# A change to a kernel

A Trainium2 kernel in raw Bass. Each change is traced through the code before it is run; then its result is given, and at the end why.

## The inputs

From the reference program:

~~~python
kernel_name = 'mk_xattn_ffn_d1_seqx_r4_cf50e4'
~~~

The reference program's inputs, by name, type and shape:

~~~text
x: float32 [2, 1024, 256]
ctx_1024: float32 [2, 77, 256]
mask_1xSxS2_ff0: float32 [1, 1024, 77]
L0_xattn_kernel_q: float32 [256, 256]
L0_xattn_bias_q: float32 [256]
L0_xattn_kernel_k: float32 [256, 256]
L0_xattn_bias_k: float32 [256]
L0_xattn_kernel_v: float32 [256, 256]
L0_xattn_bias_v: float32 [256]
L0_ffn_gate_w: float32 [256, 32]
L0_ffn_shared_gate_w: float32 [256, 512]
L0_ffn_shared_up_w: float32 [256, 512]
L0_ffn_shared_down_w: float32 [512, 256]
L0_ffn_routed_gate_w: float32 [32, 256, 512]
L0_ffn_routed_up_w: float32 [32, 256, 512]
L0_ffn_routed_down_w: float32 [32, 512, 256]
~~~

## The kernel

This version passes the check below. Parts that the changes do not touch are left out, as marked.

~~~python
from contextlib import ExitStack
import concourse.bass as bass
from concourse import mybir
ALU = mybir.AluOpType
ACT = mybir.ActivationFunctionType
AX = mybir.AxisListType
F32 = mybir.dt.float32
BF16 = mybir.dt.bfloat16
I32 = mybir.dt.int32
U32 = mybir.dt.uint32
P = 128
def build_cross_attention_moe(nc, x, ctx_in, mask, wq, bq, wk, bk, wv, bv, gate_w,
                              sh_gate_w, sh_up_w, sh_down_w, ex_gate_w, ex_up_w, ex_down_w, out):
    B, S, D = x.shape
    KV = ctx_in.shape[1]
    NE = gate_w.shape[1]
    FF = sh_gate_w.shape[1]
    T = B * S
    NT = T // P
    NTB = S // P
    NU = NT // 2
    KD = D // P
    KF = FF // P
    GT = 512
    QUADS = 4
    LW = P // QUADS
    MAX_CHUNKS = NE + (T - NE) // LW
    STORE = 16
    SLOTS = (MAX_CHUNKS + STORE - 1) // STORE * STORE
    DQ = D // QUADS
    RING = 8
    SORTED_RING = 4
    EPS = 1e-5
    SCALE = float(D) ** -0.5
    LOG_LW = LW.bit_length() - 1
    assert D == 256 and KD == 2 and GT == 4 * P and NE % RING == 0 and FF == 512
    assert SLOTS < P
    x_t = x.rearrange("b s d -> (b s) d").rearrange("(i p) d -> p i d", p=P)
    out_t = out.rearrange("b s d -> (b s) d").rearrange("(i p) d -> p i d", p=P)
    sorted_rows = nc.dram_tensor("sorted_rows", [T, D], F32, kind="Internal").ap()
    sorted_t = sorted_rows.rearrange("(i p) d -> p i d", p=P)
    slot_rows = nc.dram_tensor("slot_rows", [SLOTS * LW, D], F32, kind="Internal").ap()
    slot_c = slot_rows.rearrange("(c t) (a d) -> c a t d", t=LW, a=QUADS)
    with ExitStack() as st:
        def sb(name, shape, dt=F32):
            return st.enter_context(nc.sbuf_tensor(name, shape, dt))
        def sem(name):
            return st.enter_context(nc.semaphore(name))
        bank = [st.enter_context(nc.psum_tensor(f"bank{i}", [P, 512], F32)) for i in range(8)]
        ident = sb("ident", [P, P])
        before = sb("before", [P, P], BF16)
# ... lines 52 to 59 left out
        taken = [0]
        def carve(parts, *shape):
            n = 1
            for s_ in shape:
                n *= s_
            a = taken[0]
            taken[0] += n
            assert taken[0] <= 2 * KF * GT
            view = h_place[0:parts, a:a + n]
            if len(shape) == 2:
                view = view.rearrange("p (a b) -> p a b", a=shape[0])
            return view
# ... lines 72 to 88 left out
        y_all = late[:, 0:SLOTS * DQ].rearrange("p (c d) -> p c d", c=SLOTS)
# ... lines 90 to 99 left out
        xsT = xs_flat[:].rearrange("p (k t) -> p k t", k=KD)
# ... lines 101 to 117 left out
        def xnT_of(g):
            return xnT_last if g == 3 else xnT_first[:, g]
# ... lines 120 to 127 left out
        pos_f = sb("pos_f", [P, NT])
        pos = sb("pos", [P, NT], I32)
        count_f = sb("count_f", [P, NE])
        chunk_i = sb("chunk_i", [P, NE], I32)
        chunk_f = sb("chunk_f", [P, NE])
        chunk_cum = sb("chunk_cum", [P, NE])
        adjust = sb("adjust", [P, NE])
        padding = sb("padding", [P, NE])
        slot_f = sb("slot_f", [P, NT])
        slot_i = sb("slot_i", [P, NT], I32)
        done_before = sb("done_before", [P, NE])
        begin_f = sb("begin_f", [P, 1])
        begin = sb("begin", [1, P], I32)
        chunk_first = sb("chunk_first", [1, NE], I32)
        block_n = sb("block_n", [1, 1], I32)
        chunk_end = sb("chunk_end", [1, NE], I32)
        shg = sb("shg", [P, KD, FF])
        shu = sb("shu", [P, KD, FF])
        shd = sb("shd", [P, KF, D])
        ring_gu = sb("ring_gu", [P, RING, 2, KD, FF])
        ring_d = sb("ring_d", [P, RING, KF, D])
        taken[0] = 0
        gated_s = carve(P, P)
        h_r = carve(P, P)
        hT = carve(P, P)
        x_c = sb("x_c", [P, KD, LW])
        y_t = xn
        sorted_pair = [sorted_own[:, 0:2], sorted_own[:, 2:4]] + [
            late[:, at + 2 * D * b:at + 2 * D * (b + 1)].rearrange("p (t d) -> p t d", t=2) for b in (0, 1)]
        x_in = [sem(f"x_in{g}") for g in range(4)]
        ctx_q_in = sem("ctx_q_in")
        k_bias_in = sem("k_bias_in")
# ... lines 160 to 162 left out
        shared_in = sem("shared_in")
        gu_in = [sem(f"gu_in{s}") for s in range(RING)]
        d_in = [sem(f"d_in{s}") for s in range(RING)]
        zeros_out = sem("zeros_out")
        scattered = sem("scattered")
# ... lines 168 to 205 left out
        xsT_ready = sem("xsT_ready")
        table_ready = sem("table_ready")
        sh_gu = sem("sh_gu")
        sh_tanh = sem("sh_tanh")
        sh_h = sem("sh_h")
        sh_down = sem("sh_down")
        residual_ready = sem("residual_ready")
        x1_part = sem("x1_part")
        x0_part = sem("x0_part")
        x1_used = sem("x1_used")
        begin_ready = sem("begin_ready")
        g_done = sem("g_done")
        u_done = sem("u_done")
        silu_done = sem("silu_done")
        h_ready = sem("h_ready")
        hT_ready = sem("hT_ready")
        down_done = sem("down_done")
        y_ready = sem("y_ready")
        sum_ready = sem("sum_ready")
        pool_waited = sem("pool_waited")
        PARTS = "p (t n) -> p t n"
        FLAT = "p a b -> p (a b)"
        FREE1 = 1
        EARLY_PARTS = {t: t - 7 for t in range(7, NU + 6)}
        LATE = len(EARLY_PARTS)
        def shared_banks(n):
            if n == 3 * KF:
                return bank[4], bank[5]
            return (bank[6], bank[7]) if n < 2 * KF or n % 2 else (bank[2], bank[3])
        def chunk_count(eng):
            return eng.value_load(chunk_end[0:1, NE - 1:NE], min_val=NE, max_val=MAX_CHUNKS)
        def block_count(eng):
            return eng.value_load(block_n[0:1, 0:1], min_val=(NE - 1) // STORE, max_val=(MAX_CHUNKS - 1) // STORE)
        block = st.enter_context(nc.Block())
        @block.sync
        def _(sp):
            def load_gate_up(e, s):
                sp.dma_start(ring_gu[:, s, 0], ex_gate_w[bass.ds(e, 1)].rearrange("a (k p) f -> p (a k) f", p=P)).then_inc(gu_in[s], 16)
                sp.dma_start(ring_gu[:, s, 1], ex_up_w[bass.ds(e, 1)].rearrange("a (k p) f -> p (a k) f", p=P)).then_inc(gu_in[s], 16)
            def load_down(e, s):
                sp.dma_start(ring_d[:, s], ex_down_w[bass.ds(e, 1)].rearrange("a (m p) d -> p (a m) d", p=P)).then_inc(d_in[s], 16)
            def load_rows(dst, src, done):
                sp.dma_start(dst, src.rearrange("(k p) d -> p k d", p=P)).then_inc(done, 16)
            def load_bias(dst, src, done):
                sp.dma_start(dst[:], src.rearrange("(a d) -> a d", a=1)).then_inc(done, 16)
            sp.dma_start(ctx_sb, ctx_in.rearrange("b k d -> k b d")).then_inc(ctx_q_in, 16)
            load_rows(wq_sb, wq, ctx_q_in)
            load_rows(wk_sb, wk, k_bias_in)
            load_bias(bk_row, bk, k_bias_in)
            load_bias(bq_row, bq, k_bias_in)
            sp.dma_start(x1[:, 0:4], x_t[:, 0:4]).then_inc(x_in[0], 16)
            load_rows(wv_sb, wv, v_in)
            load_bias(bv_row, bv, v_in)
            sp.dma_start(mask_sb, mask[0].rearrange("(i p) k -> p i k", p=P)).then_inc(mask_in, 16)
            for g in range(1, 4):
                sp.dma_start(x1[:, 4 * g:4 * g + 4], x_t[:, 4 * g:4 * g + 4]).then_inc(x_in[g], 16)
            sp.dma_start(gate_sb[:], gate_w.rearrange("(k p) e -> p k e", p=P)).then_inc(gate_in, 16)
            sp.dma_start(shg[:], sh_gate_w.rearrange("(k p) f -> p k f", p=P)).then_inc(shared_in, 16)
            sp.dma_start(shu[:], sh_up_w.rearrange("(k p) f -> p k f", p=P)).then_inc(shared_in, 16)
            sp.dma_start(shd[:], sh_down_w.rearrange("(m p) d -> p m d", p=P)).then_inc(shared_in, 16)
            for s in range(RING):
                load_gate_up(s, s)
                load_down(s, s)
            sp.wait_ge(consts, 9)
            sp.dma_start(slot_rows[NE * LW:].rearrange("(p r) d -> p r d", p=P),
                         zeros[:].to_broadcast([P, (SLOTS - NE) * LW // P, D])).then_inc(zeros_out, 16)
            sp.wait_ge(scattered, 16 * NT)
            sp.wait_ge(slot_ready, 2)
            for u in range(NU):
                b = u % SORTED_RING
                if u >= SORTED_RING:
                    sp.wait_ge(sortedT_done, u - SORTED_RING + 1)
                sp.dma_start(sorted_pair[b], sorted_t[:, 2 * u:2 * u + 2]).then_inc(sorted_in[b], 16)
            sp.wait_ge(table_ready, 2)
            with sp.Fori(0, NE // RING - 1) as it:
                for s in range(RING):
                    e = RING * it + s
                    end = sp.value_load(chunk_end[0:1, bass.ds(e, 1)], min_val=1, max_val=MAX_CHUNKS)
                    sp.wait_ge(u_done, end + FREE1)
                    load_gate_up(e + RING, s)
                    sp.wait_ge(down_done, end)
                    load_down(e + RING, s)
            for u in range(NU):
                sp.wait_ge(sum_ready, u + 1)
                sp.dma_start(out_t[:, 2 * u:2 * u + 2], x1[:, 2 * u:2 * u + 2]).then_inc(out_done, 16)
            sp.wait_ge(out_done, 16 * NU)
        @block.gpsimd
        def _(pool):
            steps = [0]
            def step(ins):
                steps[0] += 1
                ins.then_inc(pool_step, 1)
                pool.wait_ge(pool_step, steps[0])
            g_ = nc.gpsimd
            step(g_.memset(ident[:], 0.0))
            g_.affine_select(out=ident[:], in_=ident[:], compare_op=ALU.not_equal, fill=1.0, base=0,
                             pattern=[[-1, P]], channel_multiplier=1).then_inc(consts, 1)
            g_.memset(ones_row[:], 1.0).then_inc(consts, 1)
            g_.memset(power[:], -0.5).then_inc(consts, 1)
            g_.memset(zeros[:], 0.0).then_inc(consts, 1)
            pool.wait_ge(consts, 4)
            def rstd_1(g):
                a = 4 * g
                pool.wait_ge(ln1_stats, 4 * g + 4)
                step(g_.tensor_scalar(var1[:, a:a + 4], mv1[:, a:a + 4, 1], EPS, None, ALU.add))
                step(g_.tensor_tensor(rstd1[:, a:a + 4], var1[:, a:a + 4], power[:, 0:4], ALU.pow))
                step(g_.tensor_tensor(shift1[:, a:a + 4], mv1[:, a:a + 4, 0], rstd1[:, a:a + 4], ALU.mult))
                g_.tensor_scalar(shift1[:, a:a + 4], shift1[:, a:a + 4], -1.0, None, ALU.mult).then_inc(rstd1_ready, 1)
            rstd_1(0)
            rstd_1(1)
            g_.memset(ones_bf[:], 1.0).then_inc(consts, 1)
            step(g_.memset(before[:], 0.0))
            g_.affine_select(out=before[:], in_=before[:], compare_op=ALU.is_ge, fill=1.0, base=0,
# ... lines 319 to 321 left out
            g_.iota(iota_p[:], pattern=[[0, 1]], base=0, channel_multiplier=1,
                    allow_small_or_imprecise_dtypes=True).then_inc(consts, 1)
            g_.memset(ones_scan[:], 1.0).then_inc(consts, 1)
            rstd_1(2)
            rstd_1(3)
            def rstd_2(u):
                a = 2 * u
                pool.wait_ge(ln2_stats, 2 * u + 2)
                step(g_.tensor_scalar(var2[:, a:a + 2], mv2[:, a:a + 2, 1], EPS, None, ALU.add))
                g_.tensor_tensor(rstd2[:, a:a + 2], var2[:, a:a + 2], power[:, 0:2], ALU.pow).then_inc(rstd2_ready, 1)
            def scores(u):
                a = 2 * u
                pool.wait_ge(tanh_ready, u + 1)
                g_.tensor_scalar(score[:, a:a + 2], half_tanh[:, a:a + 2], 0.5, 0.5, ALU.mult, ALU.add).then_inc(score_ready, 1)
            for t in range(4, NU + 7):
                if 0 <= t - 4 < NU:
                    rstd_2(t - 4)
                if 0 <= t - 7 < NU:
                    scores(t - 7)
            pool.wait_ge(xs_ready, NT)
            pool.wait_ge(pos_ready, 1)
            for i in range(NT):
                g_.indirect_dma_start(
                    out=sorted_rows, out_offset=bass.IndirectOffsetOnAxis(ap=pos[:, i:i + 1], axis=0),
                    in_=xn[:, i, :], in_offset=None).then_inc(scattered, 16)
            pool.wait_ge(scattered, 16 * NT)
            g_.memset(xsT[:, :, T:T + LW], 0.0).then_inc(xsT_ready, 1)
            pool.wait_ge(table_ready, 2)
            pool.wait_ge(begin_ready, 1)
            pool.wait_ge(xsT_ready, NU + 1)
            n_chunks = chunk_count(pool)
            blocks = block_count(pool)
            with pool.Fori(0, n_chunks) as c:
                col = pool.value_load(begin[0:1, bass.ds(c, 1)], min_val=0, max_val=T)
                pool.wait_ge(x1_used, c + FREE1)
                g_.tensor_copy(x_c[:, 1], xsT[:, 1, bass.ds(col, LW)]).then_inc(x1_part, 1)
                pool.wait_ge(u_done, c + FREE1)
                g_.tensor_copy(x_c[:, 0], xsT[:, 0, bass.ds(col, LW)]).then_inc(x0_part, 1)
            pool.wait_ge(y_stored, QUADS * 16 * (blocks + 1))
            pool.sem_inc(pool_waited, 1)
            for i in range(NT):
                g_.indirect_dma_start(
                    out=y_t[:, i, :], out_offset=None, in_=slot_rows,
                    in_offset=bass.IndirectOffsetOnAxis(ap=slot_i[:, i:i + 1], axis=0)).then_inc(y_in[i // 2], 16)
        @block.vector
        def _(dve):
            v = nc.vector
            steps = [0]
            def step(ins):
                steps[0] += 1
                ins.then_inc(dve_step, 1)
                dve.wait_ge(dve_step, steps[0])
            def layer_stats(u, stats, mv, done):
                a = 2 * u
                steps[0] += 1
                v.bn_stats(stats[:, a], x1[:, a]).then_inc(dve_step, 1)
                step(v.bn_stats(stats[:, a + 1], x1[:, a + 1]))
                for i in (a, a + 1):
                    v.bn_aggr(mv[:, i], stats[:, i]).then_inc(done, 1)
            def stage_mask(u):
                a = 2 * u
                dve.wait_ge(logits_ready, u + 1)
                c = 2 * (u % 3)
                if u >= 3:
                    dve.wait_ge(probsT_done, u - 2)
                step(v.tensor_tensor(probs[:, c:c + 2], bank[1][:, 0:2 * KV].rearrange(PARTS, t=2),
                                     mask_b[:, a // NTB, a % NTB:a % NTB + 2], ALU.add))
                v.tensor_reduce(nmax[:, a:a + 2], probs[:, c:c + 2], AX.X, ALU.max, negate=True).then_inc(scores_ready, 1)
            def stage_x1(u):
                a = 2 * u
                dve.wait_ge(probs_ready, 2 * u + 2)
                step(v.reciprocal(rsum[:, a:a + 2], psum_p[:, a:a + 2]))
                dve.wait_ge(av_ready, u + 1)
                dve.wait_ge(xn_ready, 2 * u + 2)
                for j in (0, 1):
                    v.scalar_tensor_tensor(out=x1[:, a + j], in0=bank[3][:, j * D:(j + 1) * D],
                                           scalar=rsum[:, a + j:a + j + 1], in1=x1[:, a + j],
                                           op0=ALU.mult, op1=ALU.add).then_inc(x1_ready, 1)
                dve.wait_ge(x1_ready, 2 * u + 2)
                layer_stats(u, stats2, mv2, ln2_stats)
            def stage_xn2(u):
                a = 2 * u
                dve.wait_ge(rstd2_ready, u + 1)
                dve.wait_ge(normT_done, u + 1)
                for i in (a, a + 1):
                    v.tensor_scalar(xn[:, i], x1[:, i], mv2[:, i, 0:1], rstd2[:, i:i + 1],
                                    ALU.subtract, ALU.mult).then_inc(xn2_ready, 1)
            def stage_top(u):
                a = 2 * u
                dve.wait_ge(gate_ready, u + 1)
                for j in (0, 1):
                    g = bank[5][:, j * NE:(j + 1) * NE]
                    step(v.max(top8[:, a + j], g))
                    v.max_index(idx8[:, a + j], top8[:, a + j], g).then_inc(top_ready, 1)
            def shared_h(n):
                h = h_s[:, n // KF % 2, n % KF]
                g, u = shared_banks(n)
                dve.wait_ge(sh_tanh, n + 1)
                step(v.scalar_tensor_tensor(out=h, in0=h, scalar=1.0, in1=g[:], op0=ALU.add, op1=ALU.mult))
                v.scalar_tensor_tensor(out=h, in0=h, scalar=0.5, in1=u[:], op0=ALU.mult, op1=ALU.mult).then_inc(sh_h, 1)
            def shared_residual(w):
                dve.wait_ge(sh_down, w + 1)
                rows = x1[:, 2 * w:2 * w + 2]
                v.tensor_tensor(rows, bank[4 + w % 2][:].rearrange(PARTS, t=2), rows, ALU.add).then_inc(residual_ready, 1)
            dve.wait_ge(prep_pe, 1)
            v.tensor_copy(ctxT.rearrange("p k n -> p (k n)"), bank[6][:, 0:KD * B * KV]).then_inc(prep_dve, 1)
# ... lines 428 to 435 left out
            for b in range(B):
                v.tensor_tensor(mask_b[:, b], mask_sb,
                                bias_k[:, b * KV:(b + 1) * KV].rearrange("p (a k) -> p a k", a=1).to_broadcast([P, NTB, KV]),
                                ALU.add).then_inc(prep_dve, 1)
            for u in range(2, 4):
                dve.wait_ge(x_in[u // 2], 16)
# ... lines 442 to 479 left out
            step(v.tensor_scalar(chunk_i[:], chunk_i[:], LOG_LW, None, ALU.arith_shift_right))
            step(v.tensor_copy(chunk_f[:], chunk_i[:]))
            steps[0] += 1
            v.tensor_tensor_scan(chunk_cum[:], ones_scan[:, 0:NE], chunk_f[:], 0.0, ALU.mult, ALU.add).then_inc(dve_step, 1)
            step(v.scalar_tensor_tensor(out=padding[:], in0=chunk_f[:], scalar=float(LW), in1=count_f[:],
                                        op0=ALU.mult, op1=ALU.subtract))
            step(v.tensor_tensor_scan(adjust[:], ones_scan[:, 0:NE], padding[:], 0.0, ALU.mult, ALU.add))
            step(v.tensor_tensor(adjust[:], adjust[:], padding[:], ALU.subtract))
            step(v.tensor_tensor(place, onehot[:],
                                 adjust[:].rearrange("p (a e) -> p a e", a=1).to_broadcast([P, NT, NE]), ALU.mult))
            step(v.tensor_reduce(slot_f[:], place, AX.X, ALU.add))
            step(v.tensor_tensor(slot_f[:], slot_f[:], pos_f[:], ALU.add))
            v.tensor_copy(slot_i[:], slot_f[:]).then_inc(slot_ready, 1)
            step(v.tensor_scalar(done_before[:], chunk_cum[:], iota_p[:], None, ALU.is_le))
            step(v.tensor_tensor(done_before[:], done_before[:], padding[:], ALU.mult))
            step(v.tensor_reduce(begin_f[:], done_before[:], AX.X, ALU.add))
            v.scalar_tensor_tensor(out=begin_f[:], in0=iota_p[:], scalar=float(LW), in1=begin_f[:],
                                   op0=ALU.mult, op1=ALU.subtract).then_inc(slot_ready, 1)
            step(v.tensor_scalar(block_n[:], chunk_cum[0:1, NE - 1:NE], -1.0, None, ALU.add))
            step(v.tensor_scalar(block_n[:], block_n[:], STORE.bit_length() - 1, None, ALU.arith_shift_right))
            v.tensor_copy(chunk_end[:], chunk_cum[0:1]).then_inc(table_ready, 1)
            v.tensor_tensor(chunk_first[:], chunk_cum[0:1], chunk_f[0:1], ALU.subtract).then_inc(table_ready, 1)
            shared_residual(0)
            shared_residual(1)
            for n in range(LATE, 3 * KF):
                shared_h(n)
            for w in range(2, NU - 2):
                shared_residual(w)
            dve.wait_ge(begin_done, 1)
            v.tensor_scalar(begin[:], bank[1][0:1, 0:P], float(T), None, ALU.min).then_inc(begin_ready, 1)
            def gated(c):
                dve.wait_ge(silu_done, c + 1 + FREE1)
                dve.wait_ge(u_done, c + 1 + FREE1)
                v.tensor_tensor(h_r, gated_s, bank[1][:, 0:P], ALU.mult).then_inc(h_ready, 1)
            def turn_h(c):
                dve.wait_ge(h_ready, c + 1 + FREE1)
                v.transpose(hT, h_r).then_inc(hT_ready, 1)
            def take_y(c):
                v.tensor_copy(y_all[:, bass.ds(c, 1)].rearrange("p c d -> p (c d)"), bank[2][:, 0:DQ]).then_inc(y_ready, 1)
            n_chunks = chunk_count(dve)
            shared_h(3 * KF)
            gated(0)
            turn_h(0)
            with dve.Fori(1, n_chunks) as c:
                dve.wait_ge(hT_ready, c)
                gated(c)
                dve.wait_ge(down_done, c)
                turn_h(c)
                take_y(c - 1)
            dve.wait_ge(down_done, n_chunks)
            take_y(n_chunks - 1)
            for n in range(3 * KF + 1, 4 * KF):
                shared_h(n)
            for u in range(NU):
                if u >= NU - 2:
                    shared_residual(u)
                    dve.wait_ge(residual_ready, u + 1)
                dve.wait_ge(y_in[u], 32)
                v.tensor_tensor(x1[:, 2 * u:2 * u + 2], x1[:, 2 * u:2 * u + 2], y_t[:, 2 * u:2 * u + 2], ALU.add).then_inc(sum_ready, 1)
        @block.scalar
        def _(act):
            a_ = nc.scalar
            act.wait_ge(prep_pe, 2)
            a_.copy(wqT.rearrange("p k n -> p (k n)"), bank[7][:]).then_inc(prep_act, 1)
            act.wait_ge(prep_pe, 3)
            a_.copy(bq_wide.rearrange("p k n -> p (k n)"), bank[4][:, 0:KD * P]).then_inc(prep_act, 1)
            def normalise(u):
                act.wait_ge(rstd1_ready, u // 2 + 1)
                for i in (0, 1):
                    n = 2 * u + i
                    a_.activation(xn[:, n], x1[:, n], ACT.Identity, bias=shift1[:, n:n + 1],
                                  scale=rstd1[:, n:n + 1]).then_inc(xn_ready, 1)
            def keep_normT(u):
                act.wait_ge(normT_done, u + 1)
                if u >= 2:
                    act.wait_ge(logits_ready, u - 1)
                a_.copy(pairT[:, u % 2].rearrange("p j k c -> p (j k c)"), bank[0][:]).then_inc(pairT_ready, 1)
            def exponentials(u):
                act.wait_ge(scores_ready, u + 1)
                for i in (2 * u, 2 * u + 1):
                    p_i = probs[:, 2 * (u % 3) + i % 2]
                    a_.activation(p_i, p_i, ACT.Exp, bias=nmax[:, i:i + 1],
                                  accum_out=psum_p[:, i:i + 1]).then_inc(probs_ready, 1)
            def keep_probsT(u):
                act.wait_ge(probsT_done, u + 1)
                if u >= 2:
                    act.wait_ge(av_ready, u - 1)
                a_.copy(pT[:, u % 2].rearrange("p j c -> p (j c)"), bank[2][0:KV, 0:2 * P]).then_inc(pT_ready, 1)
            def keep_norm2T(u):
                act.wait_ge(norm2T_done, u + 1)
                a_.copy(xnT_of(u // 2)[:, :, 2 * P * (u % 2):2 * P * (u % 2 + 1)].rearrange("p k (j c) -> p j k c", j=2),
                        bank[4][:].rearrange("p (j k c) -> p j k c", j=2, k=KD)).then_inc(xnT_ready, 1)
            def top_tanh(u):
                act.wait_ge(top_ready, 2 * u + 2)
                a_.activation(half_tanh[:, 2 * u:2 * u + 2], top8[:, 2 * u:2 * u + 2, 0], ACT.Tanh,
                              scale=0.5).then_inc(tanh_ready, 1)
            act.wait_ge(prep_pe, 6)
            a_.mul(qk[:].rearrange("p k n -> p (k n)"), bank[2][:, 0:KD * B * KV], SCALE).then_inc(prep_act, 1)
            normalise(0)
            act.wait_ge(prep_pe, 7)
            a_.copy(v_sb[:].rearrange("p k n -> p (k n)"), bank[3][0:KV, 0:B * D]).then_inc(prep_act, 1)
            def scaled(u):
                act.wait_ge(score_ready, u + 1)
                act.wait_ge(norm2T_done, u + 1)
                for n in (2 * u, 2 * u + 1):
                    a_.activation(xn[:, n], xn[:, n], ACT.Copy, scale=score[:, n:n + 1]).then_inc(xs_ready, 1)
            def shared_tanh(n):
                act.wait_ge(sh_gu, n + 1)
                if n % KF == 0 and n >= 2 * KF:
                    act.wait_ge(sh_down, 2 * (n // KF - 2) + 2)
                a_.activation(h_s[:, n // KF % 2, n % KF], shared_banks(n)[0][:], ACT.Tanh, scale=0.5).then_inc(sh_tanh, 1)
            for t in range(1, NU + 8):
                if 0 <= t - 3 < NU:
# ... lines 593 to 606 left out
                    shared_tanh(EARLY_PARTS[t])
            for n in range(LATE, 3 * KF):
                shared_tanh(n)
            act.wait_ge(xsT_ready, 1)
            for u in range(NU):
                act.wait_ge(sortedT_done, u + 1)
                a_.copy(xsT[:, :, 2 * P * u:2 * P * (u + 1)].rearrange("p k (j c) -> p j k c", j=2),
                        bank[6 + u % 2][:].rearrange("p (j k c) -> p j k c", j=2, k=KD)).then_inc(xsT_ready, 1)
            def silu(c):
                act.wait_ge(g_done, c + 1)
                act.wait_ge(h_ready, c + FREE1)
                a_.activation(gated_s, bank[0][:, 0:P], ACT.Silu).then_inc(silu_done, 1)
            def store_y(b, a):
                act.dma_start(slot_c[bass.ds(STORE * b, STORE), a].rearrange("c t d -> t c d"),
                              y_all[a * LW:(a + 1) * LW, bass.ds(STORE * b, STORE)]).then_inc(y_stored, 16)
            act.wait_ge(table_ready, 2)
            n_chunks = chunk_count(act)
            blocks = block_count(act)
            shared_tanh(3 * KF)
            act.wait_ge(zeros_out, 16)
            for j in range(STORE):
                silu(j)
            with act.Fori(1, blocks) as b:
                for j in range(STORE):
                    silu(STORE * b + j)
                    if j == 2:
                        act.wait_ge(y_ready, STORE * b + FREE1)
                    if j % 4 == 2:
                        store_y(b - 1, j // 4)
            with act.Fori(STORE * blocks, n_chunks) as c:
                silu(c)
            act.wait_ge(y_ready, STORE * blocks + FREE1)
            for a in range(QUADS):
                store_y(blocks - 1, a)
            act.wait_ge(y_ready, n_chunks + FREE1)
            for a in range(QUADS):
                store_y(blocks, a)
            for n in range(3 * KF + 1, 4 * KF):
                shared_tanh(n)
        @block.tensor
        def _(pe):
            te = nc.tensor
            for credit in (y_ready, silu_done, h_ready, x1_used, u_done):
                pe.sem_inc(credit, FREE1)
            pe.wait_ge(consts, 3)
            pe.wait_ge(ctx_q_in, 16 * 2)
            for k in range(KD):
                for b in range(B):
                    c = (k * B + b) * KV
                    ins = te.transpose(bank[6][:, c:c + KV], ctx_sb[:, b, k * P:(k + 1) * P], ident[0:KV, 0:KV])
            ins.then_inc(prep_pe, 1)
            for dk in range(KD):
                for ik in range(KD):
                    ins = te.transpose(bank[7][:, dk * D + ik * P:dk * D + (ik + 1) * P],
                                       wq_sb[:, ik, dk * P:(dk + 1) * P], ident[:])
            ins.then_inc(prep_pe, 1)
            pe.wait_ge(k_bias_in, 16 * 3)
            for dk in range(KD):
                ins = te.matmul(bank[4][:, dk * P:(dk + 1) * P], bq_row[:, dk * P:(dk + 1) * P],
                                ones_row[:, 0:P], start=True, stop=True)
            ins.then_inc(prep_pe, 1)
# ... lines 668 to 691 left out
            def transpose_pair(dst, src, a, done):
                for j in (0, 1):
                    for k in range(KD):
                        c = (j * KD + k) * P
                        ins = te.transpose(dst[:, c:c + P], src[:, a + j, k * P:(k + 1) * P], ident[:])
                ins.then_inc(done, 1)
            def norm_transposes(u):
                pe.wait_ge(xn_ready, 2 * u + 2)
                if u:
                    pe.wait_ge(pairT_ready, u)
                transpose_pair(bank[0], xn, 2 * u, normT_done)
            def logits(u):
                pe.wait_ge(pairT_ready, u + 1)
                if u:
                    pe.wait_ge(scores_ready, u)
                b = 2 * u // NTB
                for j in (0, 1):
                    for k in range(KD):
                        for h in (0, 1):
                            r = slice(h * 64, h * 64 + 64)
                            ins = te.matmul(bank[1][r, j * KV:(j + 1) * KV], pairT[:, u % 2, j, k, r],
                                            qk[:, k, b * KV:(b + 1) * KV], start=(k == 0), stop=(k == KD - 1))
                ins.then_inc(logits_ready, 1)
            def probs_transposes(u):
                pe.wait_ge(probs_ready, 2 * u + 2)
                if u:
                    pe.wait_ge(pT_ready, u)
                for j in (0, 1):
                    ins = te.transpose(bank[2][0:KV, j * P:(j + 1) * P], probs[:, 2 * (u % 3) + j], ident[:])
                ins.then_inc(probsT_done, 1)
            def attend(u):
                pe.wait_ge(pT_ready, u + 1)
                if u:
                    pe.wait_ge(x1_ready, 2 * u)
                for j in (0, 1):
                    ins = te.matmul(bank[3][:, j * D:(j + 1) * D], pT[:, u % 2, j], v_sb[:, 2 * u // NTB],
                                    start=True, stop=True)
                ins.then_inc(av_ready, 1)
            def norm2_transposes(u):
                pe.wait_ge(xn2_ready, 2 * u + 2)
                if u:
                    pe.wait_ge(xnT_ready, u)
                transpose_pair(bank[4], xn, 2 * u, norm2T_done)
            def gates(u):
                pe.wait_ge(xnT_ready, u + 1)
                if u:
                    pe.wait_ge(top_ready, 2 * u)
                for j in (0, 1):
                    for k in range(KD):
                        for h in range(4):
                            c = (2 * (u % 2) + j) * P + h * 32
                            ins = te.matmul(bank[5][h * 32:h * 32 + 32, j * NE:(j + 1) * NE], xnT_of(u // 2)[:, k, c:c + 32],
                                            gate_sb[:, k], start=(k == 0), stop=(k == KD - 1))
                ins.then_inc(gate_ready, 1)
            pe.wait_ge(prep_act, 4)
            pe.wait_ge(prep_dve, 4)
            def shared_up(n):
                g, m = n // KF, n % KF
                if 1 <= n < 2 * KF:
                    pe.wait_ge(sh_h, n)
                elif n > 2 * KF:
                    pe.wait_ge(sh_h, n - 1)
                pe.wait_ge(xnT_ready, 2 * g + 2)
                for w, dst in zip((shg, shu), shared_banks(n)):
                    for k in range(KD):
                        ins = te.matmul(dst[:], w[:, k, m * P:(m + 1) * P], xnT_of(g)[:, k],
                                        start=(k == 0), stop=(k == KD - 1))
                ins.then_inc(sh_gu, 1)
            def shared_down(w):
                pe.wait_ge(sh_h, KF * (w // 2 + 1))
                if w >= 2:
                    pe.wait_ge(residual_ready, w - 1)
                for j in (0, 1):
                    c = (2 * (w % 2) + j) * P
                    for m in range(KF):
                        ins = te.matmul(bank[4 + w % 2][:, j * D:(j + 1) * D], h_s[:, w // 2 % 2, m, c:c + P],
                                        shd[:, m], start=(m == 0), stop=(m == KF - 1))
                ins.then_inc(sh_down, 1)
# ... lines 770 to 790 left out
            te.matmul(bank[0][:], before[:], onehot[:].rearrange("p i e -> p (i e)"), start=True, stop=True)
            te.matmul(bank[1][:], ones_bf[:], onehot[:].rearrange("p i e -> p (i e)"), start=True, stop=True).then_inc(ranks_ready, 1)
            shared_down(0)
            shared_down(1)
# ... lines 795 to 799 left out
            def sorted_transposes(u):
                b = u % SORTED_RING
                pe.wait_ge(sorted_in[b], 16 * (u // SORTED_RING + 1))
                if u >= 2:
                    pe.wait_ge(xsT_ready, u)
                transpose_pair(bank[6 + u % 2], sorted_pair[b], 0, sortedT_done)
            for u in range(SORTED_RING):
                sorted_transposes(u)
            shared_down(5)
            pe.wait_ge(slot_ready, 2)
            te.matmul(bank[1][0:1, 0:P], begin_f[:], ident[:], start=True, stop=True).then_inc(begin_done, 1)
            for u in range(SORTED_RING, NU):
                sorted_transposes(u)
            pe.wait_ge(residual_ready, NU - 2)
            shared_up(3 * KF)
            def gate_up(c, s):
                def part(w, k):
                    columns = ring_gu[:, s, w, k].rearrange("p (b q f) -> p q b f", q=QUADS, f=LW)
                    for q in range(QUADS):
                        ins = te.matmul(bank[w][q * LW:(q + 1) * LW, 0:P].rearrange("p (b f) -> p b f", f=LW),
                                        x_c[:, k], columns[:, q], start=(k == 1), stop=(k == 0))
                    return ins
                pe.wait_ge(x1_part, c + 1)
                pe.wait_ge(silu_done, c + FREE1)
                part(0, 1)
                pe.wait_ge(h_ready, c + FREE1)
                part(1, 1).then_inc(x1_used, 1)
                pe.wait_ge(x0_part, c + 1)
                part(0, 0).then_inc(g_done, 1)
                part(1, 0).then_inc(u_done, 1)
            def down_of(n, s):
                pe.wait_ge(hT_ready, n)
                pe.wait_ge(y_ready, n)
                for m in range(KF):
                    for a in range(QUADS):
                        ins = te.matmul(bank[2][a * LW:(a + 1) * LW, 0:DQ], hT[:, m * LW:(m + 1) * LW],
                                        ring_d[:, s, m, a * DQ:(a + 1) * DQ],
                                        start=(m == 0), stop=(m == KF - 1))
                ins.then_inc(down_done, 1)
            pe.wait_ge(table_ready, 2)
            n_chunks = chunk_count(pe)
            with pe.Fori(0, NE // RING) as it:
                for s in range(RING):
                    e = RING * it + s
                    if s == 0:
                        c0 = pe.value_load(chunk_first[0:1, bass.ds(e, 1)], min_val=0, max_val=MAX_CHUNKS - 1)
                    pe.wait_ge(gu_in[s], 32 * it + 32)
                    gate_up(c0, s)
                    end = pe.value_load(chunk_end[0:1, bass.ds(e, 1)], min_val=1, max_val=MAX_CHUNKS)
                    if s:
                        down_of(c0, s - 1)
                    else:
                        with pe.If(it > 0):
                            down_of(c0, RING - 1)
                    pe.wait_ge(d_in[s], 16 * it + 16)
                    with pe.If(c0 + 1 < end):
                        with pe.Fori(c0 + 1, end) as c:
                            gate_up(c, s)
                            down_of(c, s)
                        pe.nop()
                    c0 = end
            down_of(n_chunks, RING - 1)
            shared_up(3 * KF + 1)
            pe.wait_ge(y_ready, n_chunks + FREE1)
            shared_up(3 * KF + 2)
            shared_up(3 * KF + 3)
            shared_down(6)
            shared_down(7)
    return nc
_INS = ["x", "ctx_1024", "mask_1xSxS2_ff0", "L0_xattn_kernel_q", "L0_xattn_bias_q", "L0_xattn_kernel_k",
        "L0_xattn_bias_k", "L0_xattn_kernel_v", "L0_xattn_bias_v", "L0_ffn_gate_w",
        "L0_ffn_shared_gate_w", "L0_ffn_shared_up_w", "L0_ffn_shared_down_w",
        "L0_ffn_routed_gate_w", "L0_ffn_routed_up_w", "L0_ffn_routed_down_w"]
def kernel(**inputs):
    import numpy as _np
    import concourse.bacc as _bacc
    from concourse import mybir as _mybir
    from concourse.bass_utils import run_bass_kernel_spmd as _run
    nc = _bacc.Bacc("TRN2", target_bir_lowering=False, num_devices=1)
    arrays, args = {}, []
    for name in _INS:
        a = _np.ascontiguousarray(inputs[name])
        arrays[f"in_{name}_dram"] = a
        args.append(nc.dram_tensor(f"in_{name}_dram", a.shape, _mybir.dt.from_np(a.dtype), kind="ExternalInput").ap())
    shape = inputs["x"].shape
    args.append(nc.dram_tensor("out_0_dram", shape, _mybir.dt.float32, kind="ExternalOutput").ap())
# ... lines 886 to 889 left out
~~~

## The check

Each version is built for the chip and then run in the instruction-level simulator with its race detector on. The run must end, and the outputs must be finite and agree with the reference within bounds. A version can fail by a data race, a semaphore race, a deadlock, NaN or inf, wrong values, a read of memory that it has not written, or a refusal by the build. The simulator fills memory that was never written with NaN and refuses most reads of bytes that still belong to an earlier tile. The race detector takes semaphore waits and drains, with what follows from them, as order. Queue order serves between TensorE's matmuls and transposes, except in the row-tile case below; on another engine it does not order a compute instruction's write after an earlier compute instruction's read, whatever the distance. It also counts as data races, when nothing orders them, two engines on one PSUM bank and 32-partition quadrant, reads included; two matmuls from different row tiles of one tiling mode into one bank and quadrant; and two Pool instructions in which different Q7 cores both read or both write the same 16 partitions, the cores being counted from each operand's start partition. A wait on an engine's compute instruction covers its earlier compute instructions. Most reads of SBUF or PSUM bytes last written under another tensor's name are refused, padding included.

## Change 1, to the kernel above

~~~diff
--- before.py
+++ after.py
@@ -1,3 +1,4 @@
+import functools
 from contextlib import ExitStack
 import concourse.bass as bass
 from concourse import mybir
@@ -28,12 +29,14 @@
     STORE = 16
     SLOTS = (MAX_CHUNKS + STORE - 1) // STORE * STORE
     DQ = D // QUADS
-    RING = 8
+    RING = 6
+    ROUNDS = NE // RING
+    REST = NE % RING
     SORTED_RING = 4
     EPS = 1e-5
     SCALE = float(D) ** -0.5
     LOG_LW = LW.bit_length() - 1
-    assert D == 256 and KD == 2 and GT == 4 * P and NE % RING == 0 and FF == 512
+    assert D == 256 and KD == 2 and GT == 4 * P and REST > 0 and FF == 512
     assert SLOTS < P
     x_t = x.rearrange("b s d -> (b s) d").rearrange("(i p) d -> p i d", p=P)
     out_t = out.rearrange("b s d -> (b s) d").rearrange("(i p) d -> p i d", p=P)
@@ -138,7 +141,8 @@
         done_before = sb("done_before", [P, NE])
         begin_f = sb("begin_f", [P, 1])
         begin = sb("begin", [1, P], I32)
-        chunk_first = sb("chunk_first", [1, NE], I32)
+        turn_first = sb("turn_first", [1, NE], I32)
+        turn_end = sb("turn_end", [1, NE], I32)
         block_n = sb("block_n", [1, 1], I32)
         chunk_end = sb("chunk_end", [1, NE], I32)
         shg = sb("shg", [P, KD, FF])
@@ -147,7 +151,7 @@
         ring_gu = sb("ring_gu", [P, RING, 2, KD, FF])
         ring_d = sb("ring_d", [P, RING, KF, D])
         taken[0] = 0
-        gated_s = carve(P, P)
+        g_silu = carve(P, P)
         h_r = carve(P, P)
         hT = carve(P, P)
         x_c = sb("x_c", [P, KD, LW])
@@ -212,10 +216,9 @@
         residual_ready = sem("residual_ready")
         x1_part = sem("x1_part")
         x0_part = sem("x0_part")
-        x1_used = sem("x1_used")
+        x0_used = sem("x0_used")
         begin_ready = sem("begin_ready")
-        g_done = sem("g_done")
-        u_done = sem("u_done")
+        gu_done = sem("gu_done")
         silu_done = sem("silu_done")
         h_ready = sem("h_ready")
         hT_ready = sem("hT_ready")
@@ -226,6 +229,7 @@
         PARTS = "p (t n) -> p t n"
         FLAT = "p a b -> p (a b)"
         FREE1 = 1
+        FREE2 = 2
         EARLY_PARTS = {t: t - 7 for t in range(7, NU + 6)}
         LATE = len(EARLY_PARTS)
         def shared_banks(n):
@@ -276,15 +280,18 @@
                 if u >= SORTED_RING:
                     sp.wait_ge(sortedT_done, u - SORTED_RING + 1)
                 sp.dma_start(sorted_pair[b], sorted_t[:, 2 * u:2 * u + 2]).then_inc(sorted_in[b], 16)
-            sp.wait_ge(table_ready, 2)
-            with sp.Fori(0, NE // RING - 1) as it:
+            sp.wait_ge(table_ready, 3)
+            def refill(e, s):
+                end = sp.value_load(chunk_end[0:1, bass.ds(e, 1)], min_val=1, max_val=MAX_CHUNKS)
+                sp.wait_ge(gu_done, end + FREE1)
+                load_gate_up(e + RING, s)
+                sp.wait_ge(down_done, end)
+                load_down(e + RING, s)
+            with sp.Fori(0, ROUNDS - 1) as it:
                 for s in range(RING):
-                    e = RING * it + s
-                    end = sp.value_load(chunk_end[0:1, bass.ds(e, 1)], min_val=1, max_val=MAX_CHUNKS)
-                    sp.wait_ge(u_done, end + FREE1)
-                    load_gate_up(e + RING, s)
-                    sp.wait_ge(down_done, end)
-                    load_down(e + RING, s)
+                    refill(RING * it + s, s)
+            for s in range(REST):
+                refill(RING * (ROUNDS - 1) + s, s)
             for u in range(NU):
                 sp.wait_ge(sum_ready, u + 1)
                 sp.dma_start(out_t[:, 2 * u:2 * u + 2], x1[:, 2 * u:2 * u + 2]).then_inc(out_done, 16)
@@ -346,17 +353,17 @@
                     in_=xn[:, i, :], in_offset=None).then_inc(scattered, 16)
             pool.wait_ge(scattered, 16 * NT)
             g_.memset(xsT[:, :, T:T + LW], 0.0).then_inc(xsT_ready, 1)
-            pool.wait_ge(table_ready, 2)
+            pool.wait_ge(table_ready, 3)
             pool.wait_ge(begin_ready, 1)
             pool.wait_ge(xsT_ready, NU + 1)
             n_chunks = chunk_count(pool)
             blocks = block_count(pool)
             with pool.Fori(0, n_chunks) as c:
                 col = pool.value_load(begin[0:1, bass.ds(c, 1)], min_val=0, max_val=T)
-                pool.wait_ge(x1_used, c + FREE1)
+                pool.wait_ge(x0_used, c + FREE1)
+                g_.tensor_copy(x_c[:, 0], xsT[:, 0, bass.ds(col, LW)]).then_inc(x0_part, 1)
+                pool.wait_ge(gu_done, c + FREE1)
                 g_.tensor_copy(x_c[:, 1], xsT[:, 1, bass.ds(col, LW)]).then_inc(x1_part, 1)
-                pool.wait_ge(u_done, c + FREE1)
-                g_.tensor_copy(x_c[:, 0], xsT[:, 0, bass.ds(col, LW)]).then_inc(x0_part, 1)
             pool.wait_ge(y_stored, QUADS * 16 * (blocks + 1))
             pool.sem_inc(pool_waited, 1)
             for i in range(NT):
@@ -498,7 +505,9 @@
             step(v.tensor_scalar(block_n[:], chunk_cum[0:1, NE - 1:NE], -1.0, None, ALU.add))
             step(v.tensor_scalar(block_n[:], block_n[:], STORE.bit_length() - 1, None, ALU.arith_shift_right))
             v.tensor_copy(chunk_end[:], chunk_cum[0:1]).then_inc(table_ready, 1)
-            v.tensor_tensor(chunk_first[:], chunk_cum[0:1], chunk_f[0:1], ALU.subtract).then_inc(table_ready, 1)
+            v.tensor_scalar(turn_end[:], chunk_cum[0:1], 1.0, None, ALU.add).then_inc(table_ready, 1)
+            v.scalar_tensor_tensor(out=turn_first[:], in0=chunk_cum[0:1], scalar=1.0, in1=chunk_f[0:1],
+                                   op0=ALU.add, op1=ALU.subtract).then_inc(table_ready, 1)
             shared_residual(0)
             shared_residual(1)
             for n in range(LATE, 3 * KF):
@@ -508,26 +517,20 @@
             dve.wait_ge(begin_done, 1)
             v.tensor_scalar(begin[:], bank[1][0:1, 0:P], float(T), None, ALU.min).then_inc(begin_ready, 1)
             def gated(c):
-                dve.wait_ge(silu_done, c + 1 + FREE1)
-                dve.wait_ge(u_done, c + 1 + FREE1)
-                v.tensor_tensor(h_r, gated_s, bank[1][:, 0:P], ALU.mult).then_inc(h_ready, 1)
+                dve.wait_ge(silu_done, c + 1)
+                dve.wait_ge(hT_ready, c + FREE1)
+                v.tensor_tensor(h_r, g_silu, bank[0][:, P:2 * P], ALU.mult).then_inc(h_ready, 1)
             def turn_h(c):
                 dve.wait_ge(h_ready, c + 1 + FREE1)
                 v.transpose(hT, h_r).then_inc(hT_ready, 1)
-            def take_y(c):
-                v.tensor_copy(y_all[:, bass.ds(c, 1)].rearrange("p c d -> p (c d)"), bank[2][:, 0:DQ]).then_inc(y_ready, 1)
             n_chunks = chunk_count(dve)
             shared_h(3 * KF)
             gated(0)
             turn_h(0)
             with dve.Fori(1, n_chunks) as c:
-                dve.wait_ge(hT_ready, c)
                 gated(c)
                 dve.wait_ge(down_done, c)
                 turn_h(c)
-                take_y(c - 1)
-            dve.wait_ge(down_done, n_chunks)
-            take_y(n_chunks - 1)
             for n in range(3 * KF + 1, 4 * KF):
                 shared_h(n)
             for u in range(NU):
@@ -613,32 +616,40 @@
                 a_.copy(xsT[:, :, 2 * P * u:2 * P * (u + 1)].rearrange("p k (j c) -> p j k c", j=2),
                         bank[6 + u % 2][:].rearrange("p (j k c) -> p j k c", j=2, k=KD)).then_inc(xsT_ready, 1)
             def silu(c):
-                act.wait_ge(g_done, c + 1)
+                act.wait_ge(gu_done, c + 1 + FREE1)
                 act.wait_ge(h_ready, c + FREE1)
-                a_.activation(gated_s, bank[0][:, 0:P], ACT.Silu).then_inc(silu_done, 1)
+                a_.activation(g_silu, bank[0][:, 0:P], ACT.Silu).then_inc(silu_done, 1)
+            def take_y(c):
+                act.wait_ge(down_done, c + 1)
+                a_.copy(y_all[:, bass.ds(c, 1)].rearrange("p c d -> p (c d)"), bank[2][:, 0:DQ]).then_inc(y_ready, 1)
             def store_y(b, a):
                 act.dma_start(slot_c[bass.ds(STORE * b, STORE), a].rearrange("c t d -> t c d"),
                               y_all[a * LW:(a + 1) * LW, bass.ds(STORE * b, STORE)]).then_inc(y_stored, 16)
-            act.wait_ge(table_ready, 2)
+            act.wait_ge(table_ready, 3)
             n_chunks = chunk_count(act)
             blocks = block_count(act)
             shared_tanh(3 * KF)
             act.wait_ge(zeros_out, 16)
             for j in range(STORE):
                 silu(j)
+                if j:
+                    take_y(j - 1)
             with act.Fori(1, blocks) as b:
                 for j in range(STORE):
                     silu(STORE * b + j)
+                    take_y(STORE * b + j - 1)
                     if j == 2:
-                        act.wait_ge(y_ready, STORE * b + FREE1)
+                        act.wait_ge(y_ready, STORE * b + FREE2)
                     if j % 4 == 2:
                         store_y(b - 1, j // 4)
             with act.Fori(STORE * blocks, n_chunks) as c:
                 silu(c)
-            act.wait_ge(y_ready, STORE * blocks + FREE1)
+                take_y(c - 1)
+            take_y(n_chunks - 1)
+            act.wait_ge(y_ready, STORE * blocks + FREE2)
             for a in range(QUADS):
                 store_y(blocks - 1, a)
-            act.wait_ge(y_ready, n_chunks + FREE1)
+            act.wait_ge(y_ready, n_chunks + FREE2)
             for a in range(QUADS):
                 store_y(blocks, a)
             for n in range(3 * KF + 1, 4 * KF):
@@ -646,7 +657,7 @@
         @block.tensor
         def _(pe):
             te = nc.tensor
-            for credit in (y_ready, silu_done, h_ready, x1_used, u_done):
+            for credit in (y_ready, y_ready, h_ready, hT_ready, x0_used, gu_done):
                 pe.sem_inc(credit, FREE1)
             pe.wait_ge(consts, 3)
             pe.wait_ge(ctx_q_in, 16 * 2)
@@ -812,55 +823,55 @@
                 sorted_transposes(u)
             pe.wait_ge(residual_ready, NU - 2)
             shared_up(3 * KF)
-            def gate_up(c, s):
-                def part(w, k):
-                    columns = ring_gu[:, s, w, k].rearrange("p (b q f) -> p q b f", q=QUADS, f=LW)
+            def gate_up(w, s):
+                columns = ring_gu[:, s].rearrange("p w k (m q f) -> p k q w m f", q=QUADS, f=LW)
+                def part(k):
                     for q in range(QUADS):
-                        ins = te.matmul(bank[w][q * LW:(q + 1) * LW, 0:P].rearrange("p (b f) -> p b f", f=LW),
-                                        x_c[:, k], columns[:, q], start=(k == 1), stop=(k == 0))
+                        ins = te.matmul(bank[0][q * LW:(q + 1) * LW, 0:2 * P].rearrange("p (w m f) -> p w m f", w=2, f=LW),
+                                        x_c[:, k], columns[:, k, q], start=(k == 0), stop=(k == KD - 1))
                     return ins
-                pe.wait_ge(x1_part, c + 1)
-                pe.wait_ge(silu_done, c + FREE1)
-                part(0, 1)
-                pe.wait_ge(h_ready, c + FREE1)
-                part(1, 1).then_inc(x1_used, 1)
-                pe.wait_ge(x0_part, c + 1)
-                part(0, 0).then_inc(g_done, 1)
-                part(1, 0).then_inc(u_done, 1)
-            def down_of(n, s):
-                pe.wait_ge(hT_ready, n)
-                pe.wait_ge(y_ready, n)
+                pe.wait_ge(x0_part, w)
+                pe.wait_ge(h_ready, w)
+                part(0).then_inc(x0_used, 1)
+                pe.wait_ge(x1_part, w)
+                part(1).then_inc(gu_done, 1)
+            def down_of(w, s):
+                pe.wait_ge(hT_ready, w)
+                pe.wait_ge(y_ready, w)
                 for m in range(KF):
                     for a in range(QUADS):
                         ins = te.matmul(bank[2][a * LW:(a + 1) * LW, 0:DQ], hT[:, m * LW:(m + 1) * LW],
                                         ring_d[:, s, m, a * DQ:(a + 1) * DQ],
                                         start=(m == 0), stop=(m == KF - 1))
                 ins.then_inc(down_done, 1)
-            pe.wait_ge(table_ready, 2)
+            pe.wait_ge(table_ready, 3)
             n_chunks = chunk_count(pe)
-            with pe.Fori(0, NE // RING) as it:
+            def expert(w, e, s, down_before):
+                gate_up(w, s)
+                end = pe.value_load(turn_end[0:1, bass.ds(e, 1)], min_val=2, max_val=MAX_CHUNKS + 1)
+                down_before(w)
+                pe.wait_ge(d_in[s], 16 * (e // RING if isinstance(e, int) else it) + 16)
+                with pe.If(w + 1 < end):
+                    with pe.Fori(w + 1, end) as more:
+                        gate_up(more, s)
+                        down_of(more, s)
+                    pe.nop()
+                return end
+            def after_first_round(w):
+                with pe.If(it > 0):
+                    down_of(w, RING - 1)
+            with pe.Fori(0, ROUNDS) as it:
+                w = pe.value_load(turn_first[0:1, bass.ds(RING * it, 1)], min_val=1, max_val=MAX_CHUNKS)
                 for s in range(RING):
-                    e = RING * it + s
-                    if s == 0:
-                        c0 = pe.value_load(chunk_first[0:1, bass.ds(e, 1)], min_val=0, max_val=MAX_CHUNKS - 1)
                     pe.wait_ge(gu_in[s], 32 * it + 32)
-                    gate_up(c0, s)
-                    end = pe.value_load(chunk_end[0:1, bass.ds(e, 1)], min_val=1, max_val=MAX_CHUNKS)
-                    if s:
-                        down_of(c0, s - 1)
-                    else:
-                        with pe.If(it > 0):
-                            down_of(c0, RING - 1)
-                    pe.wait_ge(d_in[s], 16 * it + 16)
-                    with pe.If(c0 + 1 < end):
-                        with pe.Fori(c0 + 1, end) as c:
-                            gate_up(c, s)
-                            down_of(c, s)
-                        pe.nop()
-                    c0 = end
-            down_of(n_chunks, RING - 1)
+                    w = expert(w, RING * it + s, s, after_first_round if s == 0 else functools.partial(down_of, s=s - 1))
+            w = pe.value_load(turn_first[0:1, RING * ROUNDS:RING * ROUNDS + 1], min_val=1, max_val=MAX_CHUNKS)
+            for s in range(REST):
+                pe.wait_ge(gu_in[s], 32 * ROUNDS + 32)
+                w = expert(w, RING * ROUNDS + s, s, functools.partial(down_of, s=s - 1 if s else RING - 1))
+            down_of(n_chunks + 1, REST - 1)
             shared_up(3 * KF + 1)
-            pe.wait_ge(y_ready, n_chunks + FREE1)
+            pe.wait_ge(y_ready, n_chunks + FREE2)
             shared_up(3 * KF + 2)
             shared_up(3 * KF + 3)
             shared_down(6)
~~~

### Trace

1. The hunks, in order.
 - `RING` goes 8→6; `ROUNDS = NE // RING` and `REST = NE % RING` are new; the assert now wants `REST > 0`.
 - `chunk_first` becomes `turn_first` and `turn_end`, [1, NE] I32.
 - `gated_s` is renamed `g_silu`, same carve.
 - Semaphores: `x1_used`→`x0_used`; `g_done` and `u_done`→`gu_done`; `FREE2` is new.
 - SP: `refill`, a loop of `ROUNDS - 1` and a tail of `REST`; `table_ready` wait 3.
 - Pool: copies `x_c[:, 0]` first, then `x_c[:, 1]`.
 - DVE: three `table_ready` increments; `gated` reads `bank[0][:, P:2 * P]`; `take_y` leaves.
 - ACT: gains `take_y` on bank 2; waits use `FREE2`.
 - PE: credits change; gate and up share bank 0; turns `w` count from 1; `expert` and the tail are new.

2. Sizes. `x_in` covers 4 groups of 4 tiles, so NT = 16, T = 2048, NU = 8. `onehot` fills one 512-column bank as `p (i e)`, consistent with NE = 32. Then MAX_CHUNKS = 32 + 2016/32 = 95, SLOTS = 96, ROUNDS = 5, REST = 2. The assert holds. SBUF shrinks by two ring slots of 8 + 4 KiB and grows by 128 bytes per partition, so space is no question.

3. Ring coverage. Initial loads put experts 0 to 5 in slots 0 to 5. The SP loop has `it` = 0..3 and loads 6..29; the tail calls `refill(24 + s, s)` and loads 30 and 31 into slots 0 and 1. PE runs rounds 0..4 for experts 0..29, then the tail for 30 and 31. The tail waits `gu_in[s]` ≥ 32·5 + 32 = 192, and slots 0 and 1 get 6 loads of 32 = 192. `d_in` in the tail: `e` is an int, 30 // 6 = 5, so 96 against 6·16 = 96. Inside the loop `e` is an expression and `it` is used: 16 to 80, equal to the loads. Each wait is for the full sum issued so far, so no partial DMA count can meet it.

4. Could a refill overwrite a slot in use? `sp.wait_ge(gu_done, end + FREE1)` with one credit means all gate/up of chunks below `end` are done; `down_done` has no credit and `end` counts the finished downs. Both cover the slot's last reader.

5. New tables. `turn_end` = cum + 1; `turn_first` = cum + 1 − own count, which is first chunk + 1. Both come from `chunk_cum` and `chunk_f`, ordered earlier by `step`; fp32 in, int32 out like the old `chunk_first`. All printed waiters ask for 3, equal to the three increments. DVE reads `chunk_end` after later `step` waits of `shared_h`. Limits: `turn_first` ≤ 95, `turn_end` ≤ 96.

6. PE turns, chunk c = w − 1. First trip: w = 1, `gate_up(1, 0)`, no down because `it > 0` is false; `end` = turn_end[0]. If expert 0 has two chunks, end = 3, 2 < 3 and `more` = 2: gate/up of chunk 1, then `down_of(2, 0)` for chunk 0, slot 0. Next w = 3 with slot 1: gate/up of chunk 2, `down_of(3, s=0)` for chunk 1. At a round start s = 0 the down uses slot 5. The tail's s = 0 uses slot 5, s = 1 slot 0; the last call `down_of(n_chunks + 1, 1)` is expert 31 in slot 1. Each down's `d_in` was waited in its own expert. `turn_first[30]` is reloaded after the loop, so no loop-local register leaks out.

7. Does `down_of(w)` wait enough? It takes chunk w − 2. `hT_ready` ≥ w with one credit means turn_h(0..w−2) done. `y_ready` ≥ w with two credits (listed twice in the credit tuple) means w − 2 `take_y`, chunks 0..w−3, so bank 2 is free. At w = 2 the credits alone meet `y_ready`; at n + 1 take_y(n−2) is needed.

8. Gate/up layout. `columns[:, k, q]` is [p, 2, 4, 32] with steps 1024, 128, 1; the output is 256 contiguous columns of bank 0 on quadrant q. Three free dims fit the 4-D operand layout that the Trainium skill's SBUF page gives, and 256 ≤ 512. Column w·128 + m·32 + f on partition q·32 + t holds feature m·128 + q·32 + f. The DVE 32×32 transpose gives hT[q·32 + f, m·32 + t], matching `ring_d`'s `(m p)`.

9. Do two accumulations in one bank clear each other? Per quadrant, one matmul with `start` at k = 0 covers gate and up together, then k = 1 adds to both. As the Trainium skill's PSUM page states, the clear reaches bank × written quadrants only; the other q values write other quadrants. There is a single group per quadrant.

10. Bank 0 is now shared by PE, ACT and DVE. silu(c) waits `gu_done` ≥ c + 2, all of chunk c. gated(c) waits `silu_done` ≥ c + 1 (the credit is dropped and so is its offset), so DVE reads after ACT, and after PE by transitivity. gate_up(w) waits `h_ready` ≥ w: one credit plus gated(0..w−2). No two engines overlap. The earlier rank matmuls in banks 0 and 1 precede `slot_ready`, which PE waited for.

11. DVE hazards. gated(c) writes `h_r` after `hT_ready` ≥ c + 1, i.e. turn_h(c−1) complete; gated(0) is met only by the credit, since turn_h(0) comes later on that queue. turn_h(c) waits `h_ready` ≥ c + 2 and `down_done` ≥ c, so PE has finished with `hT`. ACT overwrites `g_silu` after `h_ready` ≥ c + 1, i.e. gated(c−1).

12. Pool. c = 0: the `x0_used` credit, copy half 0; the `gu_done` credit, copy half 1. c = 40: `x0_used` ≥ 41 means part(0) of chunk 39 is done; `gu_done` ≥ 41 covers part(1). PE waits `x0_part` ≥ w and `x1_part` ≥ w. Nothing is overwritten early.

13. ACT order. Chunks run silu(0), silu(1), take_y(0), silu(2), take_y(1)…; the block loop ends with take_y(16·blocks − 2), the remainder starts with take_y(16·blocks − 1), and take_y(n−1) closes. At j = 2 the count 16b + 2 − 2 = 16b covers block b − 1; 16b + 2 `take_y` have been issued by then, so the self-wait ends. blocks ≥ 1 because n ≥ 32. Stores total blocks + 1, matching `y_stored`.

14. Is there a cycle? silu(c) needs gate_up(c), which needs gated(c−1); take_y(c−1) needs down(c−1), issued after gate_up(c) and needing turn_h(c−1) and take_y(c−2). turn_h(c) needs down(c−1). Every edge points to an earlier item on each queue.

15. Does ACT now race on `late`, which `y_all` aliases? take_y(0) waits down(0), which followed turn_h(0), gated(0) and silu(0); these cover earlier PE, DVE and ACT accesses, and the sorted transposes from `late` precede them on PE. Bank 2's earlier `shared_h` readers precede turn_h(0). Afterwards `shared_up(3 * KF + 2)` reuses bank 2 behind `y_ready` ≥ n + 2, all `take_y`. The layout of `late` is left out, but this order does not depend on it.

16. Weighing: no printed line gives a fault. The riskiest new access is the shared bank 0, closed by `pe.wait_ge(h_ready, w)` and `dve.wait_ge(silu_done, c + 1)`; next is ACT's read of bank 2, closed by `y_ready` with two credits. What remains is builder acceptance of the three-dim moving operand and any unseen use of a renamed name. The forecast is a pass.

Verdict before the run: it passes the check (chance of passing: 88 in 100).

### Result

The version passed the check.

## Why change 1 passed

A near version failed with a data race:

~~~text
PsumBankConflict: PSUM bank conflict (core 0): DVE READ(bank0) and the earlier Activation READ(bank0) both use PSUM bank 0, partitions 0-31, and nothing orders them: the earlier instruction is Activation instruction #106 and engine DVE is only synchronized with Activation instructions through #105.
Prior Instruction I-1304 : ACT Activation wait:S[h_ready]>=1 out=[dt.float32@h_place_set:[[4096, 128], [1, 128]]] in=[dt.float32@bank0_set:[[512, 128], [1, 128]], 0, 1, 0] func=ActivationFunctionType.Silu  update:S[silu_done]++1
[cut]
~~~

From that version to this one (the hunks that bear on the fault; 13 others are left out):

~~~diff
--- before.py
+++ after.py
@@ -514,11 +517,8 @@
             dve.wait_ge(begin_done, 1)
             v.tensor_scalar(begin[:], bank[1][0:1, 0:P], float(T), None, ALU.min).then_inc(begin_ready, 1)
-            def take_up(c):
-                dve.wait_ge(gu_done, c + 1 + FREE1)
-                v.tensor_copy(u_s, bank[0][:, P:2 * P]).then_inc(u_taken, 1)
             def gated(c):
-                dve.wait_ge(u_taken, c + 1 + FREE1)
-                dve.wait_ge(silu_done, c + 1 + FREE1)
-                v.tensor_tensor(h_r, g_silu, u_s, ALU.mult).then_inc(h_ready, 1)
+                dve.wait_ge(silu_done, c + 1)
+                dve.wait_ge(hT_ready, c + FREE1)
+                v.tensor_tensor(h_r, g_silu, bank[0][:, P:2 * P], ALU.mult).then_inc(h_ready, 1)
             def turn_h(c):
                 dve.wait_ge(h_ready, c + 1 + FREE1)
@@ -526,10 +526,7 @@
             n_chunks = chunk_count(dve)
             shared_h(3 * KF)
-            take_up(0)
             gated(0)
             turn_h(0)
             with dve.Fori(1, n_chunks) as c:
-                take_up(c)
-                dve.wait_ge(hT_ready, c)
                 gated(c)
                 dve.wait_ge(down_done, c)
@@ -661,5 +658,5 @@
         def _(pe):
             te = nc.tensor
-            for credit in (y_ready, silu_done, h_ready, x0_used, u_taken, gu_done):
+            for credit in (y_ready, y_ready, h_ready, hT_ready, x0_used, gu_done):
                 pe.sem_inc(credit, FREE1)
             pe.wait_ge(consts, 3)
@@ -827,5 +824,5 @@
             pe.wait_ge(residual_ready, NU - 2)
             shared_up(3 * KF)
-            def gate_up(c, s):
+            def gate_up(w, s):
                 columns = ring_gu[:, s].rearrange("p w k (m q f) -> p k q w m f", q=QUADS, f=LW)
                 def part(k):
~~~

The place most easily broken is PSUM bank 0, which now holds gate in columns 0 to 127 and up in columns 128 to 255, so TensorE writes it and both ACT and DVE read it. Disjoint columns do not help: the check, and the Trainium skill's PSUM page, count two engines on one bank and quadrant as a conflict, reads included.

What keeps it right is `dve.wait_ge(silu_done, c + 1)` in front of the `tensor_tensor` that reads `bank[0][:, P:2 * P]`. No credit is added to `silu_done` any more, so the count c + 1 means silu(c) has finished its read. On the other side `pe.wait_ge(h_ready, w)`, with one credit, holds the next gate/up until gated(w − 2) has read the bank, and silu's own `h_ready` wait keeps it behind the previous DVE read.

The near version had `take_up(c)`, which waited only for `gu_done` before copying `bank[0][:, P:2 * P]` to `u_s`. Silu(c) waited for the same matmuls, so nothing ordered the two reads. The message says so: a DVE read of bank 0 against an earlier Activation read, I-1304, the Silu that increments `silu_done`. The DVE instruction is not named; it is likely the `take_up` copy.

On a chip. No chip run of this version is shown, and a pass in the simulator leaves that open.

The trace in hindsight. The forecast was right. Step 10 decided it: it follows bank 0 from TensorE to ACT to DVE and back, with `silu_done` ≥ c + 1 free of credit and `h_ready` ≥ w. The counts recompute: 192 for `gu_in` and 96 for `d_in` in the tail, `y_ready` ≥ w as w − 2 copies, 16b at j = 2. Step 2 infers NE = 32 and the sizes built on it from the width of `onehot`; step 15 does not need the unprinted layout of `late`, since its argument is one of order. The pass settles for the simulator and build the doubts left in step 16: the three-dim moving operand and the renamed names.

To carry over. When two results move into one PSUM bank and different engines read them, check that each reader waits for the other's read to finish, not just for the matmul, and that the count it waits for holds no credit that its offset does not account for.
